# A change to a kernel

A Trainium2 kernel in Tile for eight cores. Each change is traced through the code before it is run; then its result is given, and at the end why.

## The inputs

From the reference program:

~~~python
kernel_name = 'mk_sandwich_d1_jaxref_r8_ff4196'
~~~

The reference program's inputs, by name, type and shape, before any split over the cores:

~~~text
L0_attn_x: bfloat16 [16, 512, 128]
L0_attn_Wq: bfloat16 [128, 128]
L0_attn_Wk: bfloat16 [128, 128]
L0_attn_Wv: bfloat16 [128, 128]
L0_attn_Wo: bfloat16 [128, 128]
L0_attn_W_down_kv: bfloat16 [128, 32]
L0_attn_W_up_k: bfloat16 [32, 128]
L0_attn_W_up_v: bfloat16 [32, 128]
L0_ffn_wq: bfloat16 [128, 128]
L0_ffn_wk: bfloat16 [128, 128]
L0_ffn_wv: bfloat16 [128, 128]
L0_ffn_wo: bfloat16 [128, 128]
L0_ffn_w_router: bfloat16 [128, 8]
L0_ffn_wg: bfloat16 [8, 128, 384]
L0_ffn_wu: bfloat16 [8, 128, 384]
L0_ffn_wd: bfloat16 [8, 384, 128]
L0_ffn_g1: bfloat16 [128]
L0_ffn_g2: bfloat16 [128]
~~~

## The kernel

This version passes the check below.

~~~python
import numpy as np
from concourse import mybir
F32 = mybir.dt.float32
BF16 = mybir.dt.bfloat16
F16 = mybir.dt.float16
ALU = mybir.AluOpType
ACTF = mybir.ActivationFunctionType
AX = mybir.AxisListType
P = "L0_attn_"
Q = "L0_ffn_"
def input_shard_spec():
    return {"L0_attn_x": (("core_a", "core_b", "hbm"), None, None)}
def _tables():
    k = np.arange(128)[:, None]
    q = np.arange(128)[None, :]
    cfix = np.minimum(1.0, np.exp(-2e-4 * (k - q)))
    p = np.arange(128)
    mask = ((p[:, None] % 32) // 8 == np.arange(4)[None, :]).astype(np.float64)
    ones = (p % 32 == 8).astype(np.float64)[:, None]
    first = np.concatenate([cfix, mask, ones], axis=1).astype(np.float32)
    inv = 1.0 / 10000.0 ** (np.arange(0, 8, 2, dtype=np.float32) / 8)
    ang = np.arange(512, dtype=np.float32)[None, :] * inv[p % 4][:, None]
    rope = np.concatenate([np.cos(ang), np.sin(ang)], axis=1).astype(np.float32)
    sel = np.zeros((128, 4, 128), np.float16)
    pat = np.zeros((128, 4, 128), np.float16)
    for i in range(4):
        for j in range(4):
            for d in range(8):
                sel[32 * i + 8 * j + d, j, 32 * i + d] = 1.0
                pat[32 * i + 8 * j + d, j, 32 * i + 8] = -0.35
    half = np.concatenate([np.eye(128, dtype=np.float16), sel.reshape(128, 512), pat.reshape(128, 512)], axis=1)
    return np.ascontiguousarray(first), np.ascontiguousarray(rope), np.ascontiguousarray(half)
def kernel(tc, ins, outs):
    nc = tc.nc
    V, G, A, T = nc.vector, nc.gpsimd, nc.scalar, nc.tensor
    out = outs[0]
    first_np, rope_np, half_np = _tables()
    d_first = nc.inline_tensor(first_np, name="tab_first")
    d_rope = nc.inline_tensor(rope_np, name="tab_rope")
    d_half = nc.inline_tensor(half_np, name="tab_half")
    from contextlib import ExitStack
    with ExitStack() as es:
        cp = es.enter_context(tc.sbuf_pool(name="const", bufs=1))
        wp = es.enter_context(tc.sbuf_pool(name="work", bufs=2))
        pstack = ExitStack()
        pool_now = [pstack.enter_context(tc.psum_pool(name="psum", bufs=1))]
        def ct(shape, dt, name):
            return cp.tile(shape, dt, name=name, tag=name)
        def wt(shape, dt, tag, bufs=2):
            return wp.tile(shape, dt, name=tag, tag=tag, bufs=bufs)
        PSB = {"sc": 2, "pv": 1, "mm": 2, "dg": 1}
        def ps(tag, shape, dt=F32):
            return pool_now[0].tile(shape, dt, name=tag, tag=tag, bufs=PSB[tag])
        nhalf = ct([128, 8], F32, "nhalf")
        G.memset(nhalf[:], -0.5)
        warm = ct([128, 1], F32, "warm")
        G.tensor_tensor(warm[:], nhalf[:, 0:1], nhalf[:, 0:1], ALU.mult)
        G.tensor_tensor(warm[:], warm[:], nhalf[:, 0:1], ALU.pow)
        tq = ct([128, 512], F32, "tq")
        G.iota(tq[:], pattern=[[1, 512]], base=-256, channel_multiplier=0, allow_small_or_imprecise_dtypes=True)
        E_ = ct([128, 1024], F32, "etab")
        Ep, Em = E_[:, 0:512], E_[:, 512:1024]
        A.activation(Ep, tq[:], ACTF.Exp, scale=1e-4)
        A.activation(Em, tq[:], ACTF.Exp, scale=-1e-4)
        xt = ct([128, 8, 128], BF16, "xt")
        xin = ins[P + "x"]
        def load_x(eng, b, h):
            eng.dma_start(
                out=xt[:, 4 * b + 2 * h : 4 * b + 2 * h + 2, :],
                in_=xin[b, 256 * h : 256 * h + 256, :].rearrange("(c p) d -> p c d", p=128),
            )
        tabi = ct([128, 128], F16, "tabi")
        ident = tabi[:]
        tab32 = ct([128, 133], F32, "tab32")
        tab16 = ct([128, 1024], F16, "tab16")
        wk = ct([128, 128], BF16, "wk")
        wv = ct([128, 128], BF16, "wv")
        wdn = ct([128, 32], BF16, "wdn")
        wq = ct([128, 128], BF16, "wq")
        wuk = ct([32, 128], BF16, "wuk")
        wuv = ct([32, 128], BF16, "wuv")
        load_x(nc.sync, 0, 0)
        load_x(nc.scalar, 0, 1)
        nc.sync.dma_start(out=wk[:], in_=ins[P + "Wk"][:, :])
        nc.scalar.dma_start(out=wv[:], in_=ins[P + "Wv"][:, :])
        nc.gpsimd.dma_start(out=tabi[:], in_=d_half[:, 0:128])
        nc.sync.dma_start(out=wdn[:], in_=ins[P + "W_down_kv"][:, :])
        nc.scalar.dma_start(out=wuk[:], in_=ins[P + "W_up_k"][:, :])
        nc.sync.dma_start(out=wq[:], in_=ins[P + "Wq"][:, :])
        nc.scalar.dma_start(out=tab32[:], in_=d_first[:, :])
        nc.sync.dma_start(out=wuv[:], in_=ins[P + "W_up_v"][:, :])
        cfix = tab32[:, 0:128]
        kmask = tab32[:, 128:132]
        onesr = tab32[:, 132:133]
        load_x(nc.sync, 1, 0)
        load_x(nc.sync, 1, 1)
        w2 = {}
        for n in ("wq", "wk", "wv"):
            w2[n] = ct([128, 128], BF16, "w2" + n)
            nc.sync.dma_start(out=w2[n][:], in_=ins[Q + n][:, :])
        wo1 = ct([128, 128], BF16, "wo1")
        wo2 = ct([128, 128], BF16, "wo2")
        for t, n in ((wo1, P + "Wo"), (wo2, Q + "wo")):
            src = ins[n][:, :].rearrange("(i j d) n -> j i d n", i=4, j=4)
            for j in range(4):
                nc.sync.dma_start(out=t[32 * j : 32 * j + 32, :], in_=src[j])
        rope = ct([128, 1024], F32, "rope")
        nc.sync.dma_start(out=rope[:], in_=d_rope[:, :])
        cosT, sinT = rope[:, 0:512], rope[:, 512:1024]
        nc.sync.dma_start(out=tab16[:], in_=d_half[:, 128:1152])
        gg = ct([128, 2], BF16, "gg")
        nc.sync.dma_start(out=gg[:, 0:1], in_=ins[Q + "g1"][:].rearrange("(p o) -> p o", o=1))
        nc.sync.dma_start(out=gg[:, 1:2], in_=ins[Q + "g2"][:].rearrange("(p o) -> p o", o=1))
        wr = ct([128, 8], BF16, "wr")
        nc.sync.dma_start(out=wr[:], in_=ins[Q + "w_router"][:, :])
        wg = ct([128, 8, 384], BF16, "wg")
        wu = ct([128, 8, 384], BF16, "wu")
        wd = ct([128, 8, 3, 128], BF16, "wd")
        nc.sync.dma_start(out=wg[:], in_=ins[Q + "wg"][:, :, :].rearrange("x d h -> d x h"))
        nc.sync.dma_start(out=wu[:], in_=ins[Q + "wu"][:, :, :].rearrange("x d h -> d x h"))
        for hc in range(3):
            nc.sync.dma_start(
                out=wd[:, :, hc, :], in_=ins[Q + "wd"][:, 128 * hc : 128 * hc + 128, :].rearrange("x p d -> p x d")
            )
        wuvp = ct([32, 4, 4, 8], BF16, "wuvp")
        wvp = ct([128, 4, 4, 8], BF16, "wvp")
        rot = {}
        gf = ct([128, 2], F32, "gf")
        acomp = ct([128, 32], F16, "acomp")
        v1s = {}
        for b in range(2):
            v1s[b] = ct([128, 4, 16, 9], F16, "v1%d" % b)
            G.memset(v1s[b][:, :, :, 8:9], 1.0)
        def prep_first():
            wkv = ct([128, 128], F16, "wkv")
            wkvT = ct([128, 128], F16, "wkvT")
            V.tensor_tensor(wkv[:], wk[:], wv[:], ALU.add)
            pt = ps("mm", [128, 512], F16)
            T.transpose(pt[:, 0:128], wkv[:], ident)
            A.copy(wkvT[:], pt[:, 0:128])
            pm = ps("mm", [128, 512], F32)
            T.matmul(pm[:, 0:32], wkvT[:], wdn[:], start=True, stop=True)
            A.copy(acomp[:], pm[:, 0:32])
            G.tensor_copy(out=wuvp[:], in_=wuv[:].rearrange("p (i j d) -> p j i d", i=4, j=4))
        def prep_second():
            G.tensor_copy(out=wvp[:], in_=w2["wv"][:].rearrange("p (i j d) -> p j i d", i=4, j=4))
            for n in ("wq", "wk"):
                rot[n] = ct([128, 16, 8], BF16, "rot" + n)
                src = w2[n][:].rearrange("p (h e) -> p h e", e=8)
                G.tensor_scalar(rot[n][:, :, 0:4], src[:, :, 4:8], -1.0, None, ALU.mult)
                G.tensor_copy(out=rot[n][:, :, 4:8], in_=src[:, :, 0:4])
            G.tensor_copy(out=gf[:], in_=gg[:])
        recall = ct([128, 2, 2, 64], F32, "recall")
        def ln_stats(mv, srcs, tag):
            for c, s in enumerate(srcs):
                st = wt([128, 6], F32, "st", 4)
                V.bn_stats(st[:], s)
                V.bn_aggr(mv[:, c, :], st[:])
        def power(dst, src, n):
            G.tensor_tensor(dst, src, nhalf[:, 0:n], ALU.pow)
        x1 = ct([128, 8, 128], F32, "x1")
        yv = ct([128, 8, 128], F32, "yv")
        hv = ct([128, 8, 128], F32, "hv")
        res = [ct([128, 2, 128], BF16, "res%d" % k) for k in range(4)]
        every = [ct([128, 8, 256], BF16, "every%d" % k) for k in range(4)]
        SC1 = 1.0 / (float(np.sqrt(np.float32(128.0))) + 1e-8)
        SC2 = float(8 ** -0.5)
        def transpose_to(dst, src, n, scale=None, tag="mm", act=False):
            pt = ps(tag, [128, 512], F16)
            for c in range(n):
                T.transpose(pt[:, 128 * c : 128 * c + 128], src[:, c, :], ident)
            if act:
                A.activation(dst, pt[:, 0 : 128 * n], ACTF.Copy, scale=1.0 if scale is None else scale)
            elif scale is None:
                V.tensor_copy(out=dst, in_=pt[:, 0 : 128 * n])
            else:
                V.tensor_scalar(dst, pt[:, 0 : 128 * n], scale, None, ALU.mult)
        ynTs = {}
        L1 = {}
        def pre1(b):
            first = b == 0
            xb = xt[:, 4 * b : 4 * b + 4, :]
            mv = wt([128, 4, 2], F32, "mv")
            ln_stats(mv, [xb[:, c, :] for c in range(4)], "a")
            ve = wt([128, 4], F32, "ve")
            V.tensor_scalar(ve[:], mv[:, :, 1], 1e-5, None, ALU.add)
            r = wt([128, 4], F32, "r")
            power(r[:], ve[:], 4)
            xn = wt([128, 4, 128], F16, "xn")
            for c in range(4):
                eng = V if first else G
                last = eng.tensor_scalar(xn[:, c, :], xb[:, c, :], mv[:, c, 0:1], r[:, c : c + 1], ALU.subtract, ALU.mult)
            L1["xn%d" % b] = last.ins
            if first:
                prep_first()
            yield
            xnT = wt([128, 512], F16, "xnT")
            transpose_to(xnT[:], xn, 4, tag="mm")
            yield
            pl = ps("sc" if first else "mm", [128, 512], F32)
            T.matmul(pl[0:32, :], acomp[:], xnT[:], start=True, stop=True)
            latT = wt([32, 512], F16, "latT")
            if first:
                A.copy(latT[:], pl[0:32, :])
            else:
                V.tensor_copy(out=latT[:], in_=pl[0:32, :])
            yield
            qq = [wt([128, 512], F16, "qs0"), wt([128, 512], F16, "qs1")]
            kms = [wt([128, 4, 512], F16, "km0"), wt([128, 4, 512], F16, "km1")]
            pq = ps("sc" if first else "mm", [128, 512], F32)
            T.matmul(pq[:], wq[:], xnT[:], start=True, stop=True)
            V.tensor_tensor(qq[0][:], pq[:], Em, ALU.mult)
            yield
            pk = ps("mm", [128, 512], F32)
            T.matmul(pk[:], wuk[:], latT[:], start=True, stop=True)
            kc0 = wt([128, 512], F16, "kc0")
            kc1 = wt([128, 512], F16, "kc1")
            if first:
                V.scalar_tensor_tensor(kms[0][:, 0, :], pk[:], kmask[:, 0:1], Ep, ALU.mult, ALU.mult)
                V.tensor_tensor(qq[1][:], pq[:], Ep, ALU.mult)
                V.scalar_tensor_tensor(kms[1][:, 0, :], pk[:], kmask[:, 0:1], Em, ALU.mult, ALU.mult)
                V.tensor_tensor(kc0[:], pk[:], Ep, ALU.mult)
                V.tensor_tensor(kc1[:], pk[:], Em, ALU.mult)
            else:
                V.tensor_tensor(kc0[:], pk[:], Ep, ALU.mult)
                G.tensor_scalar(kms[0][:, 0, :], kc0[:], kmask[:, 0:1], None, ALU.mult)
                V.tensor_tensor(kc1[:], pk[:], Em, ALU.mult)
                G.tensor_scalar(kms[1][:, 0, :], kc1[:], kmask[:, 0:1], None, ALU.mult)
                V.tensor_tensor(qq[1][:], pq[:], Ep, ALU.mult)
            yield
            pv_ = ps("mm", [128, 512], F32)
            for c in range(4):
                T.matmul(pv_[:, 128 * c : 128 * c + 128], latT[:, 128 * c : 128 * c + 128], wuvp[:].rearrange("p a b c -> p (a b c)"), start=True, stop=True)
            v1 = v1s[b]
            V.tensor_copy(out=v1[:].rearrange("p c s e -> p (c s) e")[:, :, 0:8], in_=pv_[:].rearrange("p (a e) -> p a e", e=8))
            for j in range(1, 4):
                for s, kc in ((0, kc0), (1, kc1)):
                    G.tensor_scalar(kms[s][:, j, :], kc[:], kmask[:, j : j + 1], None, ALU.mult)
            o1 = wt([128, 4, 128], F16, "o")
            L1[b] = dict(kk=kms, qq=qq, v1=v1, o1=o1)
        OFF = [[(0, 128, 384), (2, 384, 128)], [(1, 256, 256), (2, 0, 256)], [(1, 0, 128), (3, 0, 384)]]
        def attn1(b, j):
            hold = {}
            def begin():
                hold["pv"] = ps("pv", [128, 4, 4, 9], F32)
                hold["dgs"] = wt([128, 4, 512], F32, "dgs", 2)
                hold["n"] = 0
            def pvmm(src, qc, c, i):
                T.matmul(
                    hold["pv"][:, qc, i, :], src, L1[b]["v1"][:, c, j * 4 + i, :],
                    start=(hold["n"] == 0), stop=(hold["n"] >= 48), skip_group_check=True,
                )
                hold["n"] += 1
            def diag(i):
                kk, qq = L1[b]["kk"], L1[b]["qq"]
                rows = slice(32 * i, 32 * i + 32)
                dg = ps("dg", [128, 512], F32)
                for c in range(4):
                    cs = slice(128 * c, 128 * c + 128)
                    T.matmul(dg[:, cs], kk[0][rows, j, cs], qq[0][rows, cs], start=True, stop=True)
                V.tensor_tensor(
                    hold["dgs"][:, i, :].rearrange("p (c q) -> p c q", q=128), dg[:].rearrange("p (c q) -> p c q", q=128),
                    cfix.unsqueeze(1).to_broadcast([128, 4, 128]), ALU.mult,
                )
            def off_block(bk, ip):
                mine = {}
                def qk():
                    kk, qq = L1[b]["kk"], L1[b]["qq"]
                    if bk == 0 and ip == 0:
                        hold["dgs"] = wt([128, 4, 512], F32, "dgs", 2)
                        hold["n"] = 0
                    sc = ps("sc", [128, 2, 512], F32)
                    for u in range(2):
                        rows = slice(32 * (2 * ip + u), 32 * (2 * ip + u) + 32)
                        o = 0
                        for c, qs, w in OFF[bk]:
                            s = 0 if qs > 128 * c else 1
                            T.matmul(sc[:, u, o : o + w], kk[s][rows, j, 128 * c : 128 * c + 128], qq[s][rows, qs : qs + w], start=True, stop=True)
                            o += w
                    mine["pr"] = wt([128, 2, 512], BF16, "pr", 4)
                    A.activation(mine["pr"][:], sc[:], ACTF.Exp, scale=SC1)
                def pvs():
                    if bk == 0 and ip == 0:
                        hold["pv"] = ps("pv", [128, 4, 4, 9], F32)
                    for u in range(2):
                        o = 0
                        for c, qs, w in OFF[bk]:
                            for k in range(w // 128):
                                pvmm(mine["pr"][:, u, o : o + 128], qs // 128 + k, c, 2 * ip + u)
                                o += 128
                def extra():
                    if bk < 2:
                        diag(2 * bk + ip)
                return qk, pvs, extra
            def diag_block():
                mine = {}
                def qk():
                    mine["pr"] = wt([128, 4, 512], BF16, "prd", 2)
                    A.activation(mine["pr"][:], hold["dgs"][:], ACTF.Exp, scale=SC1)
                def pvs():
                    for i in range(4):
                        for c in range(4):
                            pvmm(mine["pr"][:, i, 128 * c : 128 * c + 128], c, c, i)
                    pv = hold["pv"]
                    rc = recall[:, 0, b, 16 * j : 16 * j + 16].rearrange("p (q s) -> p q s", q=4)
                    V.reciprocal(rc, pv[:, :, :, 8])
                    V.tensor_tensor(
                        L1[b]["o1"][:].rearrange("p c (j s e) -> p c j s e", j=4, e=8)[:, :, j],
                        pv[:, :, :, 0:8], rc.unsqueeze(3).to_broadcast([128, 4, 4, 8]), ALU.mult,
                    )
                return qk, pvs, None
            return [off_block(bk, ip) for bk in range(3) for ip in range(2)] + [diag_block()]
        def post1(b):
            xb = xt[:, 4 * b : 4 * b + 4, :]
            o1 = L1[b]["o1"]
            oT = wt([128, 512], F16, "oT")
            transpose_to(oT[:], o1, 4)
            yield
            pa = ps("mm", [128, 512], F32)
            for c in range(4):
                T.matmul(pa[:, 128 * c : 128 * c + 128], oT[:, 128 * c : 128 * c + 128], wo1[:], start=True, stop=True)
            yield
            mv = wt([128, 4, 2], F32, "mv")
            ln_stats(mv, [pa[:, 128 * c : 128 * c + 128] for c in range(4)], "b")
            ve = wt([128, 4], F32, "ve")
            G.tensor_scalar(ve[:], mv[:, :, 1], 1e-5, None, ALU.add)
            r = wt([128, 4], F32, "r")
            power(r[:], ve[:], 4)
            yield
            yield
            t1 = wt([128, 4, 128], F32, "t1")
            for c in range(4):
                V.tensor_scalar(t1[:, c, :], pa[:, 128 * c : 128 * c + 128], mv[:, c, 0:1], r[:, c : c + 1], ALU.subtract, ALU.mult)
            x1b = x1[:, 4 * b : 4 * b + 4, :]
            V.tensor_tensor(x1b, t1[:], xb, ALU.add)
            yield
            mv2 = wt([128, 4, 2], F32, "mv2")
            ln_stats(mv2, [x1b[:, c, :] for c in range(4)], "c")
            ve2 = wt([128, 2, 4], F32, "ve2")
            G.tensor_scalar(ve2[:, 0, :], mv2[:, :, 1], 1e-5, None, ALU.add)
            G.tensor_scalar(ve2[:, 1, :], mv2[:, :, 1], 1.0 + 1e-6, 1e-11, ALU.mult, ALU.add)
            r2 = wt([128, 2, 4], F32, "r2")
            power(r2[:].rearrange("p a b -> p (a b)"), ve2[:].rearrange("p a b -> p (a b)"), 8)
            yield
            yield
            yn = wt([128, 4, 128], F16, "yn")
            for c in range(4):
                V.tensor_scalar(yn[:, c, :], x1b[:, c, :], mv2[:, c, 0:1], r2[:, 1, c : c + 1], ALU.subtract, ALU.mult)
                G.tensor_scalar(yv[:, 4 * b + c, :], x1b[:, c, :], mv2[:, c, 0:1], r2[:, 0, c : c + 1], ALU.subtract, ALU.mult)
            yield
            ynT = wt([128, 512], F16, "ynT")
            transpose_to(ynT[:], yn, 4, gf[:, 0:1])
            ynTs[b] = ynT
            yield
        hnTs = {}
        L2 = {}
        def pre2(b):
            ynT = ynTs[b]
            rp = {}
            for n in ("wk", "wq"):
                pa = ps("mm", [128, 512], F32)
                T.matmul(pa[:], w2[n][:], ynT[:], start=True, stop=True)
                ta = wt([128, 512], F32, "ta")
                V.tensor_tensor(ta[:], pa[:], cosT, ALU.mult)
                yield
                pb = ps("mm", [128, 512], F32)
                T.matmul(pb[:], rot[n][:].rearrange("p a b -> p (a b)"), ynT[:], start=True, stop=True)
                tb = wt([128, 512], F32, "tb")
                V.tensor_tensor(tb[:], pb[:], sinT, ALU.mult)
                yield
                z = wt([128, 512], F16, "rp" + n)
                V.tensor_tensor(z[:], ta[:], tb[:], ALU.add)
                rp[n] = z
            yield
            kmx = wt([128, 1], F32, "kmx")
            V.tensor_reduce(kmx[:], rp["wk"][:], AX.X, ALU.max, apply_absolute_value=True)
            mst = wt([128, 512], F16, "mst")
            V.tensor_scalar(mst[:], tab16[:, 512:1024], kmx[:, 0:1], None, ALU.mult)
            qab = wt([128, 512], F16, "qab")
            V.scalar_tensor_tensor(qab[:], rp["wq"][:], -1.0, rp["wq"][:], ALU.mult, ALU.max)
            yield
            kx = wt([128, 4, 512], F16, "kx")
            qx = wt([128, 4, 512], F16, "qx")
            for j in range(4):
                sel = tab16[:, 128 * j : 128 * j + 128]
                yield
                pe_ = ps("mm", [128, 512], F32)
                T.matmul(pe_[:], sel, rp["wk"][:], start=True, stop=True)
                V.tensor_scalar(kx[:, j, :], pe_[:], onesr, None, ALU.add)
                yield
                pe_ = ps("mm", [128, 512], F32)
                T.matmul(pe_[:], sel, rp["wq"][:], start=True, stop=False)
                T.matmul(pe_[:], mst[:, 128 * j : 128 * j + 128], qab[:], start=False, stop=True)
                V.tensor_copy(out=qx[:, j, :], in_=pe_[:])
            yield
            pv_ = ps("mm", [128, 512], F32)
            for c in range(4):
                T.matmul(pv_[:, 128 * c : 128 * c + 128], ynT[:, 128 * c : 128 * c + 128], wvp[:].rearrange("p a b c -> p (a b c)"), start=True, stop=True)
            v2 = wt([128, 4, 16, 9], F16, "v2")
            G.memset(v2[:, :, :, 8:9], 1.0)
            V.tensor_copy(out=v2[:].rearrange("p c s e -> p (c s) e")[:, :, 0:8], in_=pv_[:].rearrange("p (a e) -> p a e", e=8))
            hnTs[b] = wt([128, 512], F16, "hnT")
            L2[b] = dict(kx=kx, qx=qx, v2=v2)
            yield
        def attn2(b, qh):
            hold = {"started": False}
            q0 = 256 * qh
            banks = []
            for c in range(2 * qh + 1):
                banks.append([(c, 0, 0, 256), (c, 1, 256, 256)])
                banks.append([(c, 2, 0, 256), (c, 3, 256, 256)])
            cl = 2 * qh + 1
            banks.append([(cl, j, 128 * j, 128) for j in range(4)])
            def block(bk, ip, begin, end):
                mine = {}
                def qk():
                    kx, qx = L2[b]["kx"], L2[b]["qx"]
                    sc = ps("sc", [128, 2, 512], F32)
                    for u in range(2):
                        rows = slice(32 * (2 * ip + u), 32 * (2 * ip + u) + 32)
                        for c, j, off, w in bk:
                            qs = q0 + 256 - w
                            T.matmul(sc[:, u, off : off + w], kx[rows, j, 128 * c : 128 * c + 128], qx[rows, j, qs : qs + w], start=True, stop=True)
                    pr = mine["pr"] = wt([128, 2, 512], BF16, "pr", 4)
                    A.activation(pr[:], sc[:], ACTF.Exp, scale=SC2)
                    n = len(bk)
                    if bk[0][0] >= 2 * qh:
                        dv = pr[:].rearrange("p u (n w) -> p u n w", n=n)[:, :, :, 0:128]
                        G.affine_select(
                            out=dv, in_=dv, pattern=[[0, 2], [0, n], [1, 128]], compare_op=ALU.is_ge, fill=0.0, base=0, channel_multiplier=-1
                        )
                def pvs():
                    if begin:
                        hold["pv"] = ps("pv", [128, 2, 16, 9], F32)
                    pv, pr, v2 = hold["pv"], mine["pr"], L2[b]["v2"]
                    for u in range(2):
                        i = 2 * ip + u
                        for c, j, off, w in bk:
                            for qi in range(2 - w // 128, 2):
                                o = off + 128 * (qi - (2 - w // 128))
                                T.matmul(
                                    pv[:, qi, j * 4 + i, :], pr[:, u, o : o + 128], v2[:, c, j * 4 + i, :],
                                    start=not hold["started"], stop=(c == 0), skip_group_check=True,
                                )
                                hold["started"] = True
                    if end:
                        rc = recall[:, 1, b, 32 * qh : 32 * qh + 32].rearrange("p (q s) -> p q s", q=2)
                        V.reciprocal(rc, pv[:, :, :, 8])
                        o2 = wt([128, 2, 128], F16, "o2")
                        V.tensor_tensor(
                            o2[:].rearrange("p c (s e) -> p c s e", e=8),
                            pv[:, :, :, 0:8], rc.unsqueeze(3).to_broadcast([128, 2, 16, 8]), ALU.mult,
                        )
                        L2[b]["o2", qh] = o2
                return qk, pvs, None
            order = sorted(range(len(banks)), key=lambda k: -banks[k][0][0])
            seq = [(k, ip) for k in order for ip in range(2)]
            return [block(banks[k], ip, n == 0, n == len(seq) - 1) for n, (k, ip) in enumerate(seq)]
        def post2(b, qh):
            hnT = hnTs[b]
            q0 = 256 * qh
            o2 = L2[b]["o2", qh]
            oT = wt([128, 256], F16, "o2T")
            transpose_to(oT[:], o2, 2)
            yield
            pa = ps("mm", [128, 512], F32)
            for c in range(2):
                T.matmul(pa[:, 128 * c : 128 * c + 128], oT[:, 128 * c : 128 * c + 128], wo2[:], start=True, stop=True)
            yield
            ch = 4 * b + 2 * qh
            hb = hv[:, ch : ch + 2, :]
            V.tensor_tensor(hb, pa[:, 0:256].rearrange("p (c d) -> p c d", d=128), yv[:, ch : ch + 2, :], ALU.add)
            mv = wt([128, 2, 2], F32, "mvh")
            ln_stats(mv, [hb[:, c, :] for c in range(2)], "d")
            ms = wt([128, 2], F32, "ms")
            V.tensor_tensor(ms[:], mv[:, :, 0], mv[:, :, 0], ALU.mult)
            V.scalar_tensor_tensor(ms[:], ms[:], 1e-6, mv[:, :, 1], ALU.add, ALU.add)
            rr = wt([128, 2], F32, "rr")
            power(rr[:], ms[:], 2)
            yield
            yield
            hn = wt([128, 2, 128], F16, "hn")
            for c in range(2):
                V.tensor_scalar(hn[:, c, :], hb[:, c, :], rr[:, c : c + 1], None, ALU.mult)
            yield
            transpose_to(hnT[:, q0 : q0 + 256], hn, 2, gf[:, 1:2])
            yield
        cbs = {}
        def router(b):
            hnT = hnTs[b]
            pl = ps("mm", [128, 512], F32)
            for c in range(4):
                T.matmul(pl[:, 8 * c : 8 * c + 8], hnT[:, 128 * c : 128 * c + 128], wr[:], start=True, stop=True)
            lg = wt([128, 4, 8], F32, "lg")
            V.tensor_copy(out=lg[:], in_=pl[:, 0:32].rearrange("p (c x) -> p c x", x=8))
            m1 = wt([128, 4], F32, "m1")
            V.tensor_reduce(m1[:], lg[:], AX.X, ALU.max)
            m1b = m1[:].unsqueeze(2).to_broadcast([128, 4, 8])
            ld = wt([128, 4, 8], F32, "ld")
            V.tensor_tensor(ld[:], lg[:], m1b, ALU.subtract)
            yield
            eq = wt([128, 4, 8], F32, "eq")
            V.tensor_scalar(eq[:], ld[:], 0.0, -1e30, ALU.is_ge, ALU.mult)
            V.tensor_tensor(eq[:], eq[:], ld[:], ALU.add)
            m2 = wt([128, 4], F32, "m2")
            V.tensor_reduce(m2[:], eq[:], AX.X, ALU.max)
            sl = wt([128, 4, 8], F32, "sl")
            V.tensor_tensor(sl[:], ld[:], m2[:].unsqueeze(2).to_broadcast([128, 4, 8]), ALU.is_ge)
            yield
            ex = wt([128, 4, 8], F32, "ex")
            A.activation(ex[:], ld[:], ACTF.Exp)
            V.tensor_tensor(ex[:], ex[:], sl[:], ALU.mult)
            yield
            sm = wt([128, 4], F32, "sm")
            V.tensor_reduce(sm[:], ex[:], AX.X, ALU.add)
            V.reciprocal(sm[:], sm[:])
            cb = wt([128, 4, 8], F16, "cb")
            V.tensor_tensor(cb[:], ex[:], sm[:].unsqueeze(2).to_broadcast([128, 4, 8]), ALU.mult)
            cbs[b] = cb
            yield
        xsa = {}
        def spread(b, x, tag):
            hnT, cb = hnTs[b], cbs[b]
            pc = ps(tag, [128, 512], F32)
            for c in range(4):
                T.matmul(pc[:, 128 * c : 128 * c + 128], cb[:, c, x : x + 1].to_broadcast([128, 128]), ident, start=True, stop=True)
            xs = wt([128, 512], F16, "xs%d" % x, 1) if b == 0 else wt([128, 512], F16, "xs", 3)
            V.tensor_tensor(xs[:], hnT[:], pc[:], ALU.mult)
            xsa[b, x] = xs
        def spreads(b):
            for x in range(8):
                spread(b, x, "mm")
                yield
        def moe(b):
            hnT = hnTs[b]
            acc = ps("acc", [128, 4, 128], F32)
            units = [(x, hc) for x in range(8) for hc in range(3)]
            pend = []
            def down(x, hc, hh):
                for c in range(4):
                    T.matmul(
                        acc[:, c, :], hh[:, 128 * c : 128 * c + 128], wd[:, x, hc, :],
                        start=(x == 0 and hc == 0 and c == 0), stop=(x == 7 and hc == 2), skip_group_check=True,
                    )
            for x, hc in units:
                if (b, x) not in xsa:
                    spread(b, x, "g")
                hs = slice(128 * hc, 128 * hc + 128)
                g = ps("g", [128, 512], F32)
                T.matmul(g[:], wg[:, x, hs], hnT[:], start=True, stop=True)
                u = ps("u", [128, 512], F32)
                T.matmul(u[:], wu[:, x, hs], xsa[b, x][:], start=True, stop=True)
                sg = wt([128, 512], F16, "sg", 4)
                A.activation(sg[:], g[:], ACTF.Silu)
                hh = wt([128, 512], F16, "hh", 4)
                V.tensor_tensor(hh[:], sg[:], u[:], ALU.mult)
                if len(pend) >= 2:
                    down(*pend.pop(0))
                pend.append((x, hc, hh))
                if hc == 1 and x < 7 and (b, x + 1) not in xsa:
                    spread(b, x + 1, "g")
                yield
            for p_ in pend:
                down(*p_)
            for k in range(2):
                ch = 4 * b + 2 * k
                f = wt([128, 2, 128], F32, "f")
                mv = wt([128, 2, 2], F32, "mvf")
                ve = wt([128, 2], F32, "vef")
                r = wt([128, 2], F32, "rf")
                V.tensor_tensor(f[:], acc[:, 2 * k : 2 * k + 2, :], hv[:, ch : ch + 2, :], ALU.add)
                ln_stats(mv, [f[:, c, :] for c in range(2)], "e")
                V.tensor_scalar(ve[:], mv[:, :, 1], 1e-5, None, ALU.add)
                power(r[:], ve[:], 2)
                for c in range(2):
                    V.tensor_scalar(f[:, c, :], f[:, c, :], mv[:, c, 0:1], r[:, c : c + 1], ALU.subtract, ALU.mult)
                V.tensor_tensor(res[2 * b + k][:], f[:], x1[:, ch : ch + 2, :], ALU.add)
            yield
        def send(cc, k):
            cc.remote_dma_broadcast_einops(every[k][:], res[k][:].rearrange("p c d -> p (c d)"), remote_sem=cc.sems[k], repeat="R p f -> S p R f")
        def store(cc, k):
            cc.wait_inc(cc.sems[k], 16, acquire=[every[k][:]])
            b, h = k // 2, k % 2
            for c in range(2):
                ov = out[:, 256 * h + 128 * c : 256 * h + 128 * c + 128, :].rearrange("(r b) p d -> b p r d", b=2)
                eng = nc.sync if c == 0 else nc.scalar
                eng.dma_start(out=ov[b], in_=every[k][:, :, 128 * c : 128 * c + 128])
        def run(gen, n=None):
            k = 0
            for _ in gen:
                k += 1
                if n is not None and k >= n:
                    return
        def weave(blocks, gen, rate):
            due = 0.0
            n = len(blocks)
            for k in range(n + 2):
                if k < n:
                    blocks[k][0]()
                if k < n and blocks[k][2]:
                    blocks[k][2]()
                if k >= 2:
                    blocks[k - 2][1]()
                due += rate
                while due >= 1:
                    due -= 1
                    next(gen, None)
        def chain(*gens):
            for g_ in gens:
                yield from g_
        def second():
            prep_second()
            yield
        ET = mybir.EngineType
        run(pre1(0))
        with tc.manual_schedule(engines={ET.PE, ET.Activation}):
            blk = []
            for b in range(2):
                for j in range(4):
                    blk += attn1(b, j)
            fill = chain(second(), pre1(1))
            weave_list = [(blk[0:28], fill, 0.34), (blk[28:], chain(post1(0), pre2(0)), 1.2)]
            weave_list.append((attn2(0, 0) + attn2(0, 1), chain(post1(1), pre2(1)), 1.6))
            weave_list.append((attn2(1, 0) + attn2(1, 1), chain(post2(0, 0), post2(0, 1), router(0), spreads(0), post2(1, 0)), 1.5))
            for lst, gen, rate in weave_list:
                weave(lst, gen, rate)
                run(gen)
            pstack.close()
            PSB.update({"g": 3, "u": 3, "acc": 1, "mm": 1})
            pool_now[0] = es.enter_context(tc.psum_pool(name="psum2", bufs=1))
            m0 = moe(0)
            fill = chain(post2(1, 1), router(1))
            for _ in range(24):
                next(m0)
                next(fill, None)
            run(fill)
            run(m0)
            cc = es.enter_context(tc.collective(replica_groups=[list(range(8))], shared_outs=[e[:] for e in every], sems=4))
            send(cc, 0)
            send(cc, 1)
            run(moe(1))
            store(cc, 0)
            store(cc, 1)
            send(cc, 2)
            send(cc, 3)
            store(cc, 2)
            store(cc, 3)
~~~

## The check

Each version is built for the chip and then run in the instruction-level simulator with its race detector on. The run must end, and the outputs must be finite and agree with the reference within bounds. A version can fail by a data race, a semaphore race, a deadlock, NaN or inf, wrong values, a read of memory that it has not written, or a refusal by the build. The simulator fills memory that was never written with NaN and refuses most reads of bytes that still belong to an earlier tile. Tile gives a tile its slot at its first write; tiles of one tag take their slots in the order in which the code first writes them, while other ready work may be reordered; a deadlock over slots is found when the kernel is built. The race detector takes semaphore waits and drains, with what follows from them, as order. Queue order serves between TensorE's matmuls and transposes, except in the row-tile case below; on another engine it does not order a compute instruction's write after an earlier compute instruction's read, whatever the distance. It also counts as data races, when nothing orders them, two engines on one PSUM bank and 32-partition quadrant, reads included; two matmuls from different row tiles of one tiling mode into one bank and quadrant; and two Pool instructions in which different Q7 cores both read or both write the same 16 partitions, the cores being counted from each operand's start partition. A wait on an engine's compute instruction covers its earlier compute instructions. Most reads of SBUF or PSUM bytes last written under another tensor's name are refused, padding included.

## Change 1, to the kernel above

~~~diff
--- before.py
+++ after.py
@@ -51,6 +51,8 @@
         PSB = {"sc": 2, "pv": 1, "mm": 2, "dg": 1}
         def ps(tag, shape, dt=F32):
             return pool_now[0].tile(shape, dt, name=tag, tag=tag, bufs=PSB[tag])
+        idle = ct([128, 512], BF16, "idle")
+        V.memset(idle[:], 0.0)
         nhalf = ct([128, 8], F32, "nhalf")
         G.memset(nhalf[:], -0.5)
         warm = ct([128, 1], F32, "warm")
@@ -277,7 +279,7 @@
                             s = 0 if qs > 128 * c else 1
                             T.matmul(sc[:, u, o : o + w], kk[s][rows, j, 128 * c : 128 * c + 128], qq[s][rows, qs : qs + w], start=True, stop=True)
                             o += w
-                    mine["pr"] = wt([128, 2, 512], BF16, "pr", 4)
+                    mine["pr"] = wt([128, 2, 512], BF16, "pr", 5)
                     A.activation(mine["pr"][:], sc[:], ACTF.Exp, scale=SC1)
                 def pvs():
                     if bk == 0 and ip == 0:
@@ -289,8 +291,9 @@
                                 pvmm(mine["pr"][:, u, o : o + 128], qs // 128 + k, c, 2 * ip + u)
                                 o += 128
                 def extra():
-                    if bk < 2:
-                        diag(2 * bk + ip)
+                    n = 2 * bk + ip - 1
+                    if 0 <= n < 4:
+                        diag(n)
                 return qk, pvs, extra
             def diag_block():
                 mine = {}
@@ -421,7 +424,7 @@
                         for c, j, off, w in bk:
                             qs = q0 + 256 - w
                             T.matmul(sc[:, u, off : off + w], kx[rows, j, 128 * c : 128 * c + 128], qx[rows, j, qs : qs + w], start=True, stop=True)
-                    pr = mine["pr"] = wt([128, 2, 512], BF16, "pr", 4)
+                    pr = mine["pr"] = wt([128, 2, 512], BF16, "pr", 5)
                     A.activation(pr[:], sc[:], ACTF.Exp, scale=SC2)
                     n = len(bk)
                     if bk[0][0] >= 2 * qh:
@@ -591,20 +594,25 @@
                 k += 1
                 if n is not None and k >= n:
                     return
-        def weave(blocks, gen, rate):
+        def busy(cols):
+            t = ps("mm", [128, 512], F32)
+            T.matmul(t[:, 0:cols], idle[:, 0:128], idle[:, 0:cols], start=True, stop=True)
+        tail = []
+        def weave(blocks, gen, rate, cols):
             due = 0.0
-            n = len(blocks)
-            for k in range(n + 2):
-                if k < n:
-                    blocks[k][0]()
-                if k < n and blocks[k][2]:
-                    blocks[k][2]()
-                if k >= 2:
-                    blocks[k - 2][1]()
+            for qk, pvs, extra in blocks:
+                if len(tail) >= 3:
+                    tail.pop(0)()
+                if extra:
+                    extra()
                 due += rate
                 while due >= 1:
                     due -= 1
                     next(gen, None)
+                if cols:
+                    busy(cols)
+                qk()
+                tail.append(pvs)
         def chain(*gens):
             for g_ in gens:
                 yield from g_
@@ -619,12 +627,24 @@
                 for j in range(4):
                     blk += attn1(b, j)
             fill = chain(second(), pre1(1))
-            weave_list = [(blk[0:28], fill, 0.34), (blk[28:], chain(post1(0), pre2(0)), 1.2)]
-            weave_list.append((attn2(0, 0) + attn2(0, 1), chain(post1(1), pre2(1)), 1.6))
-            weave_list.append((attn2(1, 0) + attn2(1, 1), chain(post2(0, 0), post2(0, 1), router(0), spreads(0), post2(1, 0)), 1.5))
-            for lst, gen, rate in weave_list:
-                weave(lst, gen, rate)
-                run(gen)
+            weave(blk[0:28], fill, 0.34, 256)
+            run(fill)
+            fill = chain(post1(0), pre2(0))
+            weave(blk[28:31], chain(), 0, 256)
+            weave(blk[31:], fill, 1.2, 256)
+            run(fill)
+            fill = chain(post1(1), pre2(1))
+            last = attn2(0, 0) + attn2(0, 1)
+            weave(last[:3], chain(), 0, 400)
+            weave(last[3:], fill, 1.6, 256)
+            run(fill)
+            last = attn2(1, 0) + attn2(1, 1)
+            fill = chain(post2(0, 0), post2(0, 1), router(0), spreads(0), post2(1, 0))
+            weave(last[:3], chain(), 0, 400)
+            weave(last[3:], fill, 1.5, 300)
+            while tail:
+                tail.pop(0)()
+            run(fill)
             pstack.close()
             PSB.update({"g": 3, "u": 3, "acc": 1, "mm": 1})
             pool_now[0] = es.enter_context(tc.psum_pool(name="psum2", bufs=1))
~~~

### Trace

1. The hunks, in order.
   - `idle` is a new const tile [128, 512] BF16, zeroed on VectorE.
   - Tag `pr` goes from 4 to 5 buffers in both attentions.
   - `extra` shifts its diagonal index by one block.
   - `busy` adds a matmul into tag `mm`.
   - `weave` now keeps a shared `tail` of three pending `pvs` and calls `qk` last.
   - The driver splits each phase into a first three-block weave without filler and a remainder with filler, then drains `tail` before `run(fill)` and `pstack.close()`.

2. Is `idle` written before use, and legal? `V.memset(idle[:], 0.0)` precedes every `busy`, and Tile supplies the wait. The matmul reads two bf16 SBUF operands, K=128 and M=128, with at most 400 fp32 columns, so 1600 bytes of one 2 KiB bank. Zeros cannot produce NaN, and nothing reads `t`.

3. Does the shifted diagonal index still cover all four? n = 2*bk + ip - 1 gives -1, 0, 1, 2, 3, 4 over the six off blocks, so `diag` runs for 0..3 at blocks 1 to 4. `hold["dgs"]` is created in block 0's `qk`, before block 1's `extra`. The diagonal block's `qk` is the seventh block, after all four writes. The count closes.

4. Does the pv accumulation keep its order? `tail` is FIFO. Each off block issues 2 x 4 = 8 `pvmm` calls, so six give 48; the diagonal block adds 16. The first call has n = 0 and start set, and `hold["n"]` was zeroed by block 0's `qk`. The next group's `pv` tile is first written only after the previous group's diagonal `pvs`, so one `pv` buffer is enough.

5. Does a reader run before the delayed `pvs` that feeds it?
   - After `blk[0:28]` the tail holds blocks 25, 26 and 27. `blk[28:31]` pops exactly those, and 27 finishes `o1` of batch 0 before `post1(0)` starts in the next weave.
   - The three tails of batch 1 are popped by `last[:3]` of attn2(0), before `post1(1)`.
   - `o2` of (0, 1) is set by the third pop in the last phase, before `post2(0, 0)` and `post2(0, 1)`.
   - `post2(1, 0)` begins at the 25th `next` (6 + 6 + 4 + 8 yields before it). The 17 remaining blocks at 1.5 give 25 steps, and `o2` of (1, 0) was set when the ninth block popped.
   - `o2` of (1, 1) is set by the `while tail` drain, before `post2(1, 1)` in the MoE phase.
   No key is missing.

6. Can `busy` starve tag `mm`, which has two slots? `post1` holds `pa` across several yields; `busy` then cycles through the other slot, since its tile has only one accessor. In `pre1(1)`, `pq` stays live while `pk` is taken, but `kc0`, `kc1` and `qq[1]` are all traced in that same step, so both are released without any later TensorE instruction. Slots come from a free pool, so no cycle appears.

7. Does `busy` conflict with a K=32 matmul such as `pk` in the same bank? `busy` uses the whole array and `pk` a 32-row tile, which are different tiling modes. The counted race is between different row tiles of one mode. Queue order serves here, with evacuation waits around each read.

8. Are five `pr` slots enough for the delay? After the pop at most two pending `pvs` remain, and the new `qk` makes three. That suffices, but the buffer costs 2048 bytes per partition and `idle` costs 1024. Does the SBUF total still fit? The tags are many, so the sum is taken in bytes per partition with 32-byte padding.

9. Const pool before the change.
   - `nhalf`, `warm`, `tq`, `etab`, `xt`: 32 + 32 + 2048 + 4096 + 2048 = 8256.
   - `tabi` 256, `tab32` 544, `tab16` 2048: 11104.
   - `wk`, `wv`, `wq` 768, `wdn` 64, `wuk`/`wuv` 512, `w2` 768, `wo1`/`wo2` 512: 13728.
   - `rope` 4096, `gg` 32, `wr` 32, then `wg`, `wu`, `wd` at 6144 each: 36320.
   - `wuvp`/`wvp` 512, `gf` 32, `acomp` 64, two `v1` 2304, `wkv`/`wkvT` 512, `rot` 512, `recall` 1024: 41280.
   - `x1`, `yv`, `hv` 12288, `res` 2048, `every` 16384: 72000.
   With `idle` it becomes 73024.

10. Work pool after the change.
    - `st` 128, `mv`/`ve`/`r` 192, `xn`/`xnT`/`latT` 6144, `qs0`/`qs1` 4096, `km0`/`km1` 16384, `kc0`/`kc1` 4096, `o` 2048: 33088.
    - `dgs` 16384, `pr` 5 x 2048 = 10240, `prd` 8192: 67904.
    - `oT` 2048, `t1` 4096, `mv2`/`ve2`/`r2` 192, `yn`/`ynT` 4096, `ta`/`tb` 8192, `rpwk`/`rpwq` 4096: 90624.
    - `kmx` 64, `mst`/`qab` 4096, `kx`/`qx` 16384, `v2` 2304, `hnT` 2048: 115520.
    - `o2`/`o2T` 2048, `mvh`/`ms`/`rr` 192, `hn` 1024, router tiles 1600: 120384.
    - `xs0`..`xs7` 8192, `xs` 3072, `sg`/`hh` 8192, `f` 2048, `mvf`/`vef`/`rf` 192: 142080.

11. Total after: 73024 + 142080 = 215104 bytes. Total before: 72000 + 140032 = 212032 bytes. The Trainium skill, on its SBUF page, gives 224 KiB active less 16 KiB of DMA-descriptor scratch, about 208 KiB usable, which is 212992 bytes. The earlier version fits with 960 bytes to spare, in line with that limit. The new one is 2112 bytes over it. Either addition alone would already exceed the 960 bytes.

12. Can something give the bytes back? Both pools stay open to the end through `es`, every const tile has its own tag, and each two-buffer work tag is used for both batches or halves. `pstack.close()` frees PSUM only. Nothing printed reclaims SBUF.

13. Weighing: the reordered tail, the diagonal shift, the `mm` sharing and the pv groups all trace clean, so no race, deadlock or wrong value is expected from them. The space total is the one fault, and it is met at allocation, before any run. What remains uncertain is the exact limit, which the page gives as approximate. The forecast is that the build will refuse the kernel for lack of SBUF space.

Verdict before the run: the build refuses it (chance of passing: 20 in 100).

### Result

The version was refused by the build.

~~~text
ValueError: Not enough space for pool "work" with 138.75 kb per partition, max_allocated=0 in MemoryType.SB. There was 136.53125 kb per partition left
Pool allocated at kernel.py:55
~~~

## Trying a fix

Steps 8 to 11 found it. The message's 138.75 kb is step 10's 142080 bytes; the 136.53125 kb left is 139808, so 2272 must go. Four `pr` slots suffice and return 2048; a 384-column `idle` returns 256.

~~~diff
--- before.py
+++ after.py
@@ -52,5 +52,5 @@
         def ps(tag, shape, dt=F32):
             return pool_now[0].tile(shape, dt, name=tag, tag=tag, bufs=PSB[tag])
-        idle = ct([128, 512], BF16, "idle")
+        idle = ct([128, 384], BF16, "idle")
         V.memset(idle[:], 0.0)
         nhalf = ct([128, 8], F32, "nhalf")
@@ -280,5 +280,5 @@
                             T.matmul(sc[:, u, o : o + w], kk[s][rows, j, 128 * c : 128 * c + 128], qq[s][rows, qs : qs + w], start=True, stop=True)
                             o += w
-                    mine["pr"] = wt([128, 2, 512], BF16, "pr", 5)
+                    mine["pr"] = wt([128, 2, 512], BF16, "pr", 4)
                     A.activation(mine["pr"][:], sc[:], ACTF.Exp, scale=SC1)
                 def pvs():
@@ -425,5 +425,5 @@
                             qs = q0 + 256 - w
                             T.matmul(sc[:, u, off : off + w], kx[rows, j, 128 * c : 128 * c + 128], qx[rows, j, qs : qs + w], start=True, stop=True)
-                    pr = mine["pr"] = wt([128, 2, 512], BF16, "pr", 5)
+                    pr = mine["pr"] = wt([128, 2, 512], BF16, "pr", 4)
                     A.activation(pr[:], sc[:], ACTF.Exp, scale=SC2)
                     n = len(bk)
@@ -636,10 +636,10 @@
             fill = chain(post1(1), pre2(1))
             last = attn2(0, 0) + attn2(0, 1)
-            weave(last[:3], chain(), 0, 400)
+            weave(last[:3], chain(), 0, 384)
             weave(last[3:], fill, 1.6, 256)
             run(fill)
             last = attn2(1, 0) + attn2(1, 1)
             fill = chain(post2(0, 0), post2(0, 1), router(0), spreads(0), post2(1, 0))
-            weave(last[:3], chain(), 0, 400)
+            weave(last[:3], chain(), 0, 384)
             weave(last[3:], fill, 1.5, 300)
             while tail:
~~~

The const pool becomes 72768 bytes and the work pool 140032, together 212800 against 212832, so 32 bytes remain. `weave` pops before `qk`, so at most three `pr` tiles are live, and the fourth slot's last readers stand earlier in the TensorE order. The two 400-column calls shrink with `idle`. The remaining risk is a slot deadlock or race in the new order that the refusal hid; the trace of the order makes that unlikely. Chance of passing: 84 in 100.

The patched version passed the check.

The run confirms that the sizes fit and that the new order passes with four `pr` slots; the patched version was not run on a chip, and no hunk was tested alone. The patch cures the fault. It gives up the fifth `pr` buffer and 16 columns of `busy` in six blocks. Another place to mend, not tried here, is the moving operand of `busy`, which could be a `to_broadcast` of one column of a 128-column `idle`. That would spare the 16 columns but not the fifth `pr` buffer, whose 2048 bytes alone exceed the 800 that were free.

## Why change 1 failed

A pool must fit in what remains of SBUF when it is allocated. The rule stands in the message itself; the Trainium skill's SBUF page gives only about 208 KiB usable. The `const` tiles plus the space left sum to 212832 bytes, 160 below 208 KiB. Before the change a margin of 800 bytes protected these pools, and either addition alone exceeds it.

On a chip. The build refuses this version, so no program exists and nothing reaches a chip.

The trace in hindsight. Step 11 decided it, on the sums of steps 9 and 10, which hold.

Two figures in step 11 are false because the limit was taken as exactly 212992. "The earlier version fits with 960 bytes to spare" should be 800, and "2112 bytes over it" should be 2272. Its claim that either addition alone is too much still holds against 800. Step 1 also errs in saying that the driver splits each phase: the first, `weave(blk[0:28], fill, 0.34, 256)`, is not split and has its filler from the start. Nothing in the forecast rests on that.

The refusal settles the doubt of step 13 about the exact limit, but it stopped the build at allocation and tested none of step 13's findings on race, deadlock or wrong value. The patched version keeps the delayed tail, the diagonal shift and the `mm` sharing, and its pass bears those findings out with four `pr` slots. No second fault showed.

To carry over. When a change adds a const tile or a buffer to a tag in a kernel whose SBUF is nearly full, sum every padded tag of both pools in bytes and compare the growth with the remaining margin. Treat the page's 208 KiB as approximate when that margin is under a kilobyte.
